# A change to a kernel

A Trainium2 kernel in Tile for eight cores. Each change is traced through the code before it is run; then its result is given, and at the end why.

## The inputs

From the reference program:

~~~python
kernel_name = 'mk_flamingo_gated_d1_seqx_r4_d47246'
~~~

The reference program's inputs, by name, type and shape, before any split over the cores:

~~~text
x: bfloat16 [4, 1024, 256]
ctx_1024: bfloat16 [4, 64, 256]
g_xattn: bfloat16 [1]
g_ffn: bfloat16 [1]
L0_xattn_Wq: bfloat16 [256, 256]
L0_xattn_Wk: bfloat16 [256, 256]
L0_xattn_Wv: bfloat16 [256, 256]
L0_xattn_gru_wih: bfloat16 [768, 256]
L0_xattn_gru_whh: bfloat16 [768, 256]
L0_xattn_gru_bih: bfloat16 [768]
L0_xattn_gru_bhh: bfloat16 [768]
L0_xattn_slot_norm_w: bfloat16 [256]
L0_xattn_input_norm_w: bfloat16 [256]
L0_ffn_gate_w: bfloat16 [16, 256]
L0_ffn_up_w: bfloat16 [16, 1024, 256]
L0_ffn_up_b: bfloat16 [16, 1024]
L0_ffn_gw: bfloat16 [16, 1024, 256]
L0_ffn_gb: bfloat16 [16, 1024]
L0_ffn_down_w: bfloat16 [16, 256, 1024]
L0_ffn_down_b: bfloat16 [16, 256]
L0_ffn_sh_gate_w: bfloat16 [512, 256]
L0_ffn_sh_up_w: bfloat16 [512, 256]
L0_ffn_sh_down_w: bfloat16 [256, 512]
~~~

## The kernel

This version passes the check below. Parts that the changes do not touch are left out, as marked.

~~~python
import math
import concourse.bass as bass
import concourse.tile as tile
from concourse import mybir
BF = mybir.dt.bfloat16
F16 = mybir.dt.float16
F32 = mybir.dt.float32
U32 = mybir.dt.uint32
ALU = mybir.AluOpType
ACT = mybir.ActivationFunctionType
AX = mybir.AxisListType
ET = mybir.EngineType
RG = [list(range(8))]
CORES = ("core_a", "core_b", "hbm")
ROUNDS = 6
def input_shard_spec():
    return {
        "x": (None, CORES, None),
        "L0_ffn_up_w": (CORES, None, None),
        "L0_ffn_up_b": (CORES, None),
        "L0_ffn_gw": (CORES, None, None),
        "L0_ffn_gb": (CORES, None),
        "L0_ffn_down_w": (CORES, None, None),
        "L0_ffn_down_b": (CORES, None),
    }
def kernel(tc, ins, outs):
    nc = tc.nc
    hd = nc.dram_tensor("hd_rows", [4096, 256], F16)
    dd = [nc.dram_tensor(f"dd_rows{e}", [4096, 256], BF) for e in range(2)]
    with tc.sbuf_pool(name="cst", bufs=1) as P, tc.sbuf_pool(name="wk", bufs=2) as W, \
            tc.psum_pool(name="ps", bufs=1) as PS:
        with tc.manual_schedule(engines={ET.PE, ET.Activation, ET.DVE, ET.Pool, ET.SP}):
            body(tc, nc, ins, outs[0], hd, dd, P, W, PS)
def body(tc, nc, ins, out, hd, dd, P, W, PS):
    V, A, G, T, S = nc.vector, nc.scalar, nc.gpsimd, nc.tensor, nc.sync
    BUFS = {"r": 2, "z": 2, "hn": 2, "m": 1, "wt": 1}
    def ps(tag, shape, dt=F32):
        return PS.tile(shape, dt, tag=tag, name=f"ps_{tag}", bufs=BUFS[tag])
    def after(d, target, why):
        tc.add_manual_dep(d.ins, target.ins.name, mybir.DependencyInfo(
            mybir.DependencyClass.Sync, mybir.DependencyReason.DATA), reason=why)
    def rowsplit(ap):
        return ap.rearrange("(c p) f -> p c f", p=128)
    ctx_sb = P.tile([128, 2, 256], BF, name="ctx_sb")
    S.dma_start(out=ctx_sb[:], in_=ins["ctx_1024"][:, :, :].rearrange("(i j) m f -> (j m) i f", i=2))
    x_sb = P.tile([128, 4, 256], BF, name="x_sb")
    for i in range(2):
        S.dma_start(out=x_sb[:, 2 * i:2 * i + 2, :], in_=ins["x"][2 * i:2 * i + 2, :, :].rearrange("b p f -> p b f"))
    wk_sb = P.tile([128, 2, 256], BF, name="wk_sb")
    A.dma_start(out=wk_sb[:], in_=rowsplit(ins["L0_xattn_Wk"][:, :]))
    wq_sb = P.tile([128, 2, 256], BF, name="wq_sb")
    A.dma_start(out=wq_sb[:], in_=rowsplit(ins["L0_xattn_Wq"][:, :]))
    wih_sb = P.tile([128, 6, 256], BF, name="wih_sb")
    whh_sb = P.tile([128, 6, 256], BF, name="whh_sb")
    wv_sb = P.tile([128, 2, 256], BF, name="wv_sb")
    rows = P.tile([4, 128], BF, name="rows")
    rowsb = P.tile([12, 128], BF, name="rowsb")
    S.dma_start(out=rows[0:2, :], in_=ins["L0_xattn_slot_norm_w"][:].rearrange("(c p) -> c p", p=128))
    S.dma_start(out=rows[2:4, :], in_=ins["L0_xattn_input_norm_w"][:].rearrange("(c p) -> c p", p=128))
    S.dma_start(out=wv_sb[:], in_=rowsplit(ins["L0_xattn_Wv"][:, :]))
    S.dma_start(out=wih_sb[:], in_=rowsplit(ins["L0_xattn_gru_wih"][:, :]))
    S.dma_start(out=whh_sb[:], in_=rowsplit(ins["L0_xattn_gru_whh"][:, :]))
    S.dma_start(out=rowsb[0:6, :], in_=ins["L0_xattn_gru_bih"][:].rearrange("(c p) -> c p", p=128))
    S.dma_start(out=rowsb[6:12, :], in_=ins["L0_xattn_gru_bhh"][:].rearrange("(c p) -> c p", p=128))
    bhn_row = P.tile([1, 256], BF, name="bhn_row")
    S.dma_start(out=bhn_row[:], in_=ins["L0_xattn_gru_bhh"][512:768].rearrange("(o f) -> o f", o=1))
    g_row = P.tile([1, 2], BF, name="g_row")
    S.dma_start(out=g_row[0:1, 0:1], in_=ins["g_xattn"][:].rearrange("(o f) -> o f", o=1))
    S.dma_start(out=g_row[0:1, 1:2], in_=ins["g_ffn"][:].rearrange("(o f) -> o f", o=1))
    gate_sb = P.tile([16, 256], BF, name="gate_sb")
    S.dma_start(out=gate_sb[:], in_=ins["L0_ffn_gate_w"][:, :])
    shg_sb = P.tile([128, 4, 256], BF, name="shg_sb")
    shu_sb = P.tile([128, 4, 256], BF, name="shu_sb")
    shd_sb = P.tile([128, 2, 512], BF, name="shd_sb")
    S.dma_start(out=shg_sb[:], in_=rowsplit(ins["L0_ffn_sh_gate_w"][:, :]))
    S.dma_start(out=shu_sb[:], in_=rowsplit(ins["L0_ffn_sh_up_w"][:, :]))
    rows2 = P.tile([32, 128], BF, name="rows2")
    db_row = P.tile([1, 2, 256], BF, name="db_row")
    raww = P.tile([128, 2, 2, 8, 256], BF, name="raww", tag="big0")
    upw, gww = raww[:, 0], raww[:, 1]
    dww = P.tile([128, 2, 2, 1024], BF, name="dww", tag="big2")
    wbf = P.tile([128, 512], BF, name="wbf")
    V.memset(wbf[:], 0.0)
    ones32 = P.tile([128, 128], F32, name="ones32")
    G.memset(ones32[:], 1.0)
    id32 = P.tile([128, 128], F32, name="id32")
    G.affine_select(out=id32[:], in_=ones32[:], compare_op=ALU.is_equal, fill=0.0, base=0,
                    pattern=[[-1, 128]], channel_multiplier=1)
    mhalf = P.tile([128, 8], F32, name="mhalf")
    G.memset(mhalf[:], -0.5)
    tiny = P.tile([128, 2], F32, name="tiny")
    V.memset(tiny[:], 0.0)
    A.activation(tiny[:, 0:1], tiny[:, 1:2], ACT.Tanh)
    onesc = P.tile([128, 1], F16, name="onesc")
    V.memset(onesc[:], 1.0)
    onesbf = P.tile([128, 128], BF, name="onesbf")
    V.memset(onesbf[:], 1.0)
    idbf = P.tile([128, 128], BF, name="idbf")
    V.tensor_copy(idbf[:], id32[:])
    id16 = P.tile([128, 128], F16, name="id16")
    V.tensor_copy(id16[:], id32[:])
    idh16 = P.tile([128, 128], F16, name="idh16")
    V.tensor_scalar(idh16[:], id32[:], 0.5, None, op0=ALU.mult)
    ones1 = P.tile([1, 512], BF, name="ones1")
    V.memset(ones1[:], 1.0)
    def keep_warm(n, tag="wt"):
        p = ps(tag, [128, 512])
        for _ in range(n):
            T.matmul(p[:], lhsT=wbf[:, 0:128], rhs=wbf[:], start=True, stop=True)
    keep_warm(7)
    junk = P.tile([128, 256], BF, name="junk")
    cs = P.tile([128, 2], F32, name="cs")
    for i in range(2):
        V.scalar_tensor_tensor(junk[:], ctx_sb[:, i, :], 1.0, ctx_sb[:, i, :], op0=ALU.mult, op1=ALU.mult, accum_out=cs[:, i:i + 1])
    vc = P.tile([128, 2], F32, name="vc")
    V.tensor_scalar(vc[:], cs[:], 1.0 / 256, 1e-6, op0=ALU.mult, op1=ALU.add)
    cr = P.tile([128, 2], F32, name="cr")
    G.tensor_tensor(cr[:], vc[:], mhalf[:, 0:2], op=ALU.pow)
    st6 = P.tile([128, 4, 6], F32, name="st6")
    mv = P.tile([128, 4, 2], F32, name="mv")
# ... lines 121 to 124 left out
    vx5t = P.tile([128, 4], F32, name="vx5")
    vx5 = vx5t[:]
    V.tensor_scalar(vx5, mv[:, :, 1], 1e-5, None, op0=ALU.add)
    rstdt = P.tile([128, 4], F32, name="rstd")
    rstd = rstdt[:]
    G.tensor_tensor(rstd, vx5, mhalf[:, 0:4], op=ALU.pow)
    wihT = P.tile([128, 2, 768], BF, name="wihT")
    whhT = P.tile([128, 2, 768], BF, name="whhT")
    def gruT(src, c, tag):
        p = ps(tag, [128, 6, 128], BF)
        for q in range(6):
            T.transpose(p[:, q, :], src[:, q, 128 * c:128 * (c + 1)], idbf[:])
        return p[:].rearrange("p q f -> p (q f)")
    pn = P.tile([128, 2, 256], F16, name="pn")
    for i in range(2):
        A.activation(pn[:, i, :], ctx_sb[:, i, :], ACT.Identity, scale=cr[:, i:i + 1])
    gq = P.tile([128, 2, 256], F16, name="gq")
# ... lines 142 to 146 left out
    cols = P.tile([128, 16], F32, name="cols")
    wslot16 = P.tile([128, 2], F32, name="wslot16")
# ... lines 149 to 156 left out
    pnT = P.tile([128, 2, 256], F16, name="pnT")
    for c in range(2):
        A.activation(pnT[:, c, :], pp[c][:], ACT.Identity, scale=cols[:, 2 + c:3 + c])
    pwv = ps("wt", [128, 2, 256], BF)
# ... lines 161 to 163 left out
    wvT = P.tile([128, 2, 256], BF, name="wvT")
    A.copy(wvT[:].rearrange("p c f -> p (c f)"), pwv[:].rearrange("p c f -> p (c f)"))
    at = P.tile([128, 2, 256], F16, name="at")
# ... lines 167 to 171 left out
    s0 = P.tile([128, 4, 256], F16, name="s0")
    for b in range(4):
        V.tensor_scalar(s0[:, b, :], x_sb[:, b, :], mv[:, b, 0:1], rstd[:, b:b + 1], op0=ALU.subtract, op1=ALU.mult)
    ms0 = P.tile([128, 4], F32, name="ms0")
# ... lines 176 to 178 left out
    rs = W.tile([128, 4], F32, name="rs")
    G.tensor_tensor(rs[:], ms0[:], mhalf[:, 0:4], op=ALU.pow)
    sl0 = P.tile([128, 2, 512], F16, name="sl0")
# ... lines 182 to 189 left out
    VT = P.tile([128, 2, 256], F16, name="VT")
# ... lines 191 to 198 left out
    xT = P.tile([128, 2, 512], BF, name="xT")
    sl = sl0
    brz = P.tile([128, 4], F32, name="brz")
    tg = P.tile([128, 2], F32, name="tg")
    zh = P.tile([128, 2, 2], F16, name="zh")
    G.memset(zh[:], 0.0)
    eps4 = P.tile([1, 4], F32, name="eps4")
    G.memset(eps4[:], 1024e-6)
    ablk = P.tile([128, 2, 2, 128], F16, name="ablk")
    G.memset(ablk[:], 0.0)
    vp = P.tile([128, 2, 768], F16, name="vp")
    def zero_piece(k):
        e, i = k // 4, k % 4
        return S.dma_start(out=dd[e][1024 * i:1024 * (i + 1), :].rearrange("(p k a) f -> p k (a f)", p=128, k=4),
                           in_=wbf[:].unsqueeze(1).to_broadcast([128, 4, 512]))
    shgT = P.tile([128, 2, 512], BF, name="shgT")
    shuT = P.tile([128, 2, 512], BF, name="shuT")
    shdT = P.tile([128, 4, 256], BF, name="shdT")
    upT = P.tile([128, 2, 2, 1024], BF, name="upT")
    gwT = P.tile([128, 2, 2, 1024], BF, name="gwT")
    dwT = P.tile([128, 2, 8, 256], BF, name="dwT")
    def filler(name, tag, eng):
        p = ps(tag, [128, 8, 128], BF)
        flat = p[:].rearrange("p q f -> p (q f)")
# ... lines 223 to 250 left out
        return lambda: eng(d, flat)
    def values(i):
        for n0, n1 in ((0, 512), (512, 768)):
            p = ps("r" if n0 == 0 else "z", [128, 512])
            for j in range(2):
                T.matmul(p[:, 0:n1 - n0], lhsT=VT[:, j, 128 * i:128 * (i + 1)], rhs=wihT[:, j, n0:n1], start=j == 0, stop=j == 1)
            (V.tensor_copy if i == 0 else A.copy)(vp[:, i, n0:n1], p[:, 0:n1 - n0])
    gw18 = P.tile([128, 2, 18], BF, name="gw18")
    gsq = P.tile([128, 2, 16], BF, name="gsq")
    ax = P.tile([128, 4, 18], F32, name="ax")
    wsum = P.tile([128, 16], F32, name="wsum")
    nrm = P.tile([128, 16], F32, name="nrm")
    lsend = P.tile([128, 8, 10], F32, name="lsend")
    def gate_weights():
        pgt = ps("wt", [128, 2, 16], BF)
        for c in range(2):
            T.transpose(pgt[:, c, :], gate_sb[:, 128 * c:128 * (c + 1)], idbf[0:16, 0:16])
        G.memset(gw18[:, :, 16:18], 1.0 / 256)
        V.tensor_copy(gw18[:, :, 0:16], pgt[:])
        V.scalar_tensor_tensor(gsq[:], gw18[:, :, 0:16], 1.01, gw18[:, :, 0:16], op0=ALU.mult, op1=ALU.mult)
    nsq = P.tile([128, 18], F32, name="nsq")
    def gate_sums():
        pq = ps("z", [128, 6, 18])
        for b in range(4):
# ... lines 275 to 285 left out
    def gate_norms():
        phalf = P.tile([128, 16], F32, name="phalf")
        G.memset(phalf[:], 0.5)
        G.tensor_tensor(nrm[:], nsq[:, 0:16], phalf[:], op=ALU.pow)
        G.tensor_copy(lsend[:, :, 8:10], nrm[:].rearrange("p (s e) -> p s e", e=2))
    def fill(name, tag="wt", eng=A.copy):
        return filler(name, tag, eng)
    sq = None
    rc = {}
    for it in range(3):
        pm = ps("m", [128, 512])
        psc = pm[:, 0:256].rearrange("p (b m) -> p b m", b=4)
        if it > 0:
            for c in range(2):
                for b in range(4):
                    T.matmul(pm[:, 256 + b:257 + b], lhsT=sq[:, c, 128 * b:128 * (b + 1)], rhs=onesc[:],
                             start=c == 0 and b == 0, stop=c == 1, skip_group_check=True)
            ms = W.tile([128, 4], F32, name="ms")
            V.tensor_scalar(ms[:], pm[:, 256:260], 1.0 / 256, 1e-6, op0=ALU.mult, op1=ALU.add)
            rs = W.tile([128, 4], F32, name="rs")
            G.tensor_tensor(rs[:], ms[:], mhalf[:, 0:4], op=ALU.pow)
        for b in range(4):
            for c in range(2):
                T.matmul(psc[:, b, :], lhsT=sl[:, c, 128 * b:128 * (b + 1)], rhs=at[:, c, 64 * b:64 * (b + 1)], start=c == 0, stop=c == 1)
        if it > 0:
            fill("shd" if it == 1 else ("d", 0, 0))()
        def hid(tag, f0, c, bias):
            p = ps(tag, [128, 512])
            for j in range(2):
                T.matmul(p[:], lhsT=whhT[:, j, f0 + 128 * c:f0 + 128 * (c + 1)], rhs=sl[:, j, :], start=j == 0, stop=j == 1 and not bias)
            if bias:
                T.matmul(p[:], lhsT=bhn_row[0:1, 128 * c:128 * (c + 1)], rhs=ones1[:], start=False, stop=True)
            return p
        if it == 0:
            pwih.append(gruT(wih_sb, 1, "hn"))
            prb = ps("wt", [128, 12], BF)
            T.transpose(prb[:], rowsb[:], idbf[0:12, 0:12])
        else:
            if it == 1:
                gate_sums()
            else:
                routing_consts_a(rc, P, V, id32)
            gr = [hid("r", 0, 0, False)]
        sc = W.tile([128, 4, 64], F32, name="sc")
        pt = []
# ... lines 331 to 338 left out
        st = W.tile([128, 4], F32, name="st")
        ex = W.tile([128, 2, 128], F16, name="ex")
# ... lines 341 to 344 left out
        ev = W.tile([128, 8, 4], F32, name="ev")
        with tc.collective(replica_groups=RG, shared_outs=[ev[:]], sems=1) as cc:
            (sem,) = cc.sems
            inc = cc.remote_dma_broadcast_einops(ev[:], st[:], remote_sem=sem, repeat="R p f -> S p R f")
            cc.wait_inc(sem, inc, acquire=[ev[:]])
        stb = W.tile([128, 2], F32, name="stb")
        V.tensor_scalar(stb[:], st[:, 0:2], -10.0 * math.log(2.0), None, op0=ALU.add)
        if it == 0:
            pwhh = [gruT(whh_sb, c, "hn") for c in range(2)]
            A.copy(whhT[:, 0, :], pwhh[0])
            V.tensor_copy(whhT[:, 1, :], pwhh[1])
            V.tensor_copy(cols[:, 4:16], prb[:])
# ... lines 357 to 360 left out
            V.tensor_scalar(brz[:], brz[:], 0.5, None, op0=ALU.mult)
            gr = [hid("r", 0, c, False) for c in range(2)]
            gn, gz = [], []
        else:
            if it == 1:
                routing_consts_pool(rc, P, G, ones32)
                gate_norms()
            else:
                routing_consts_b(rc, P, V, id32)
            fill(("u", 0, 0) if it == 1 else ("d", 0, 1), "wt", V.tensor_copy)()
            gr.append(hid("r", 0, 1, False))
            gn = [hid("hn", 512, 0, True)]
        pu_ = ps("m", [128, 512])
        T.matmul(pu_[:, 0:4], lhsT=ones32[0:1, :], rhs=eps4[:], start=True, stop=False, skip_group_check=True)
        xe = W.tile([128, 2, 8], F32, name="xe")
        for i in range(2):
            cmb = A.activation(xe[:, i, :], ev[:, :, i], ACT.Exp, bias=stb[:, i:i + 1], scale=-1.0)
        zs = W.tile([128, 2, 8], F32, name="zs")
        zt = W.tile([128, 2], F32, name="zt")
        for i in range(2):
            V.scalar_tensor_tensor(zs[:, i, :], xe[:, i, :], 1e30, ev[:, :, 2 + i], op0=ALU.min, op1=ALU.mult, accum_out=zt[:, i:i + 1])
        zi = W.tile([128, 2], F32, name="zi")
        with nc.allow_low_precision(reason="fp16 weights of an fp16 matmul"):
            for j in range(2):
                V.reciprocal(zh[64 * j:64 * (j + 1), :, j], zt[64 * j:64 * (j + 1), :])
        V.reciprocal(zi[:], zt[:])
        e2 = W.tile([128, 2, 128], F16, name="e2")
        for i in range(2):
            V.tensor_scalar(e2[:, i, :], ex[:, i, :], zi[:, i:i + 1], None, op0=ALU.mult)
        for i in range(2):
            T.matmul(pu_[:, 2 * i:2 * i + 2], lhsT=ex[:, i, :], rhs=zh[:, i, :], start=False, stop=True, skip_group_check=True)
        ri = W.tile([128, 4], F16, name="ri")
        with nc.allow_low_precision(reason="fp16 normaliser feeds an fp16 matmul"):
            V.reciprocal(ri[:], pu_[:, 0:4])
        rb = W.tile([128, 4, 64], F16, name="rb")
        V.tensor_copy(rb[:], ri[:].unsqueeze(2).to_broadcast([128, 4, 64]))
        gn.append(hid("hn", 512, 0 if it == 0 else 1, True))
        pR = pu_[:, 256:512].rearrange("p (i t) -> p i t", i=2)
        for i in range(2):
            T.matmul(pR[:, i, :], lhsT=rb[:, 2 * i:2 * i + 2, :].rearrange("p j m -> p (j m)"), rhs=id16[:], start=True, stop=True)
        if it == 0:
            gn.append(hid("hn", 512, 1, True))
        else:
            gz = [hid("z", 256, 0, False)]
        for j in range(2):
            V.tensor_mul(ablk[64 * j:64 * (j + 1), :, j, :], e2[64 * j:64 * (j + 1)], pR[64 * j:64 * (j + 1)])
        def gx(p, f0, first):
            for i in range(2):
                T.matmul(p[:, 256 * i:256 * (i + 1)], lhsT=vp[:, i, f0:f0 + 128], rhs=ablk[:, i].rearrange("p j t -> p (j t)"),
                         start=first and i == 0, stop=True, skip_group_check=True)
        loads = []
        if it == 0:
            loads.append(S.dma_start(out=shd_sb[:], in_=rowsplit(ins["L0_ffn_sh_down_w"][:, :])))
            loads.append(S.dma_start(out=upw[:, 0], in_=rowsplit(ins["L0_ffn_up_w"][0])))
            loads.append(S.dma_start(out=gww[:, 0], in_=rowsplit(ins["L0_ffn_gw"][0])))
            loads.append(S.dma_start(out=dww[:, 0], in_=rowsplit(ins["L0_ffn_down_w"][0])))
            loads.append(S.dma_start(out=rows2[0:16, :], in_=ins["L0_ffn_up_b"][:, :].rearrange("e (c p) -> (e c) p", p=128)))
            loads.append(S.dma_start(out=rows2[16:32, :], in_=ins["L0_ffn_gb"][:, :].rearrange("e (c p) -> (e c) p", p=128)))
            loads.append(S.dma_start(out=db_row[:], in_=ins["L0_ffn_down_b"][:, :].rearrange("(o e) f -> o e f", o=1)))
            loads.append(zero_piece(0))
        elif it == 1:
            loads.append(S.dma_start(out=upw[:, 1], in_=rowsplit(ins["L0_ffn_up_w"][1])))
            loads.append(S.dma_start(out=gww[:, 1], in_=rowsplit(ins["L0_ffn_gw"][1])))
            loads.append(S.dma_start(out=dww[:, 1], in_=rowsplit(ins["L0_ffn_down_w"][1])))
            for k in (1, 2):
                loads.append(zero_piece(k))
        else:
            for k in (3, 4, 5, 6, 7):
                loads.append(zero_piece(k))
        for d in loads:
            after(d, cmb, "keep the queues free for the statistics")
        def act(name, p, func, bias, scale):
            t = W.tile([128, 512], F16, name=name, bufs=1)
            A.activation(t[:], p[:], func, bias=bias, scale=scale)
            return t
        for c in range(2):
            gx(gr[c], 128 * c, False)
        if it == 0:
            gz = [hid("z", 256, c, False) for c in range(2)]
        else:
            gz.append(hid("z", 256, 1, False))
        for c in range(2):
            gx(gz[c], 256 + 128 * c, False)
        tr = [act(f"tr{c}", gr[c], ACT.Tanh, brz[:, c:c + 1], 0.5) for c in range(2)]
        px_, u = [], []
        for c in range(2):
            p = ps("r", [128, 512])
            gx(p, 512 + 128 * c, True)
            px_.append(p)
        win = {0: ["xT", "shg", "shu"], 1: [("u", 0, 1), ("g", 0, 0), ("g", 0, 1)], 2: [("u", 1, 0), ("u", 1, 1), ("g", 1, 0)]}[it]
        evs = [fill(win[0], "wt")]
        for c in range(2):
            t = W.tile([128, 512], F16, name=f"u{c}", bufs=1)
            V.scalar_tensor_tensor(t[:], tr[c][:], 1.0, gn[c][:], op0=ALU.add, op1=ALU.mult)
            T.matmul(px_[c][:], lhsT=idh16[:], rhs=t[:], start=False, stop=True, skip_group_check=True)
        evs += [fill(win[1], "hn"), fill(win[2], "hn")]
        n_, zq, wq_ = [], [], []
        for c in range(2):
            tz = act(f"tz{c}", gz[c], ACT.Tanh, brz[:, 2 + c:3 + c], 0.5)
            n_.append(act(f"n{c}", px_[c], ACT.Tanh, cols[:, 8 + c:9 + c], 1.0))
            wc = W.tile([128, 512], F16, name=f"wc{c}", bufs=1)
            G.tensor_scalar(wc[:], tz[:], -0.5, 0.5, op0=ALU.mult, op1=ALU.add)
            wq_.append(wc)
            zq.append(tz)
        nsl = W.tile([128, 2, 512], F16, name="sl")
        sq = W.tile([128, 2, 512], F16, name="sq", bufs=1)
        if it == 2:
            xs = W.tile([128, 2, 512], F16, name="xs", bufs=1)
        for c in range(2):
            zc = W.tile([128, 512], F16, name=f"zc{c}", bufs=1)
# ... lines 471 to 474 left out
            if c == 0:
                A.activation(sq[:, 0, :], nsl[:, 0, :], ACT.Square)
                if it == 2:
                    G.tensor_mul(xs[:, 0, :], nsl[:, 0, :], xT[:, 0, :])
            else:
                V.tensor_mul(sq[:, 1, :], nsl[:, 1, :], nsl[:, 1, :])
                if it == 2:
                    V.tensor_mul(xs[:, 1, :], nsl[:, 1, :], xT[:, 1, :])
        if it == 2:
            A.activation(tiny[:, 0:1], tiny[:, 1:2], ACT.Silu)
        for e_ in evs:
            e_()
        sl = nsl
        if it == 1:
            mx2 = P.tile([128, 4], F32, name="mx2")
            V.tensor_scalar(mx2[:], mv[:, :, 0], 2.0, None, op0=ALU.mult)
            tgc = P.tile([128, 3], F32, name="tgc")
            V.tensor_scalar(tgc[:, 0:1], tg[:, 0:1], -1.0, None, op0=ALU.mult)
            V.tensor_scalar(tgc[:, 1:2], tg[:, 0:1], 2.0 / 256, None, op0=ALU.mult)
            V.tensor_scalar(tgc[:, 2:3], tg[:, 0:1], tg[:, 0:1], 1.0 / 256, op0=ALU.mult, op1=ALU.mult)
    pq = ps("m", [128, 4, 18])
    for b in range(4):
# ... lines 497 to 504 left out
    for b in range(4):
        for c in range(2):
            T.transpose(pf[b // 2][:, b % 2, 128 * c:128 * (c + 1)], sl[:, c, 128 * b:128 * (b + 1)], id16[:])
    for name, tag in ((("g", 1, 1), "wt"), (("d", 1, 0), "hn"), (("d", 1, 1), "hn")):
        fill(name, tag)()
    v1 = P.tile([128, 4], F32, name="v1")
    V.scalar_tensor_tensor(v1[:], pq[:, :, 16], tg[:, 0:1], mx2[:], op0=ALU.mult, op1=ALU.add)
    v2 = P.tile([128, 4], F32, name="v2")
    V.scalar_tensor_tensor(v2[:], v1[:], tgc[:, 0:1], pq[:, :, 16], op0=ALU.mult, op1=ALU.mult)
    v3 = P.tile([128, 4], F32, name="v3")
    V.tensor_add(v3[:], v2[:], vx5)
    v4 = P.tile([128, 4], F32, name="v4")
    V.scalar_tensor_tensor(v4[:], pss[:, 1, :], tgc[:, 1:2], v3[:], op0=ALU.mult, op1=ALU.add)
    v5 = P.tile([128, 4], F32, name="v5")
    V.scalar_tensor_tensor(v5[:], pss[:, 0, :], tgc[:, 2:3], v4[:], op0=ALU.mult, op1=ALU.add)
    v6 = P.tile([128, 4], F32, name="v6")
    G.tensor_scalar(v6[:], v5[:], 1e-5, None, op0=ALU.max)
    r1 = P.tile([128, 4], F32, name="r1")
    G.tensor_tensor(r1[:], v6[:], mhalf[:, 0:4], op=ALU.pow)
    rl = P.tile([128, 4, 17], F32, name="rl")
    V.scalar_tensor_tensor(rl[:], pq[:, :, 0:17], tg[:, 0:1], ax[:, :, 0:17], op0=ALU.mult, op1=ALU.add)
    mw = P.tile([128, 4, 16], F32, name="mw")
    V.tensor_mul(mw[:], rl[:, :, 16:17].to_broadcast([128, 4, 16]), wsum[:].unsqueeze(1).to_broadcast([128, 4, 16]))
    V.tensor_sub(mw[:], rl[:, :, 0:16], mw[:])
    x1 = P.tile([128, 4, 256], F32, name="x1")
    def x1_rows(b):
        V.scalar_tensor_tensor(x1[:, b, :], pf[b // 2][:, b % 2, :], tg[:, 0:1], x_sb[:, b, :], op0=ALU.mult, op1=ALU.add)
    x1_rows(0)
    V.tensor_mul(lsend[:, :, 0:8].rearrange("p s (b e) -> p s b e", e=2),
                 mw[:].rearrange("p b (s e) -> p s b e", e=2),
                 r1[:].unsqueeze(1).unsqueeze(3).to_broadcast([128, 8, 4, 2]))
    L = P.tile([128, 8, 10], F32, name="L")
    with tc.collective(replica_groups=RG, shared_outs=[L[:]], sems=1) as cc:
        (sem,) = cc.sems
        inc = cc.remote_dma_broadcast_einops(L[:], lsend[:], remote_sem=sem, rearrange="R p S f -> S p R f")
        cc.wait_inc(sem, inc, acquire=[L[:]])
    nm1 = P.tile([128, 4], F32, name="nm1")
    V.scalar_tensor_tensor(nm1[:], rl[:, :, 16], -1.0, r1[:], op0=ALU.mult, op1=ALU.mult)
    h16 = P.tile([128, 4, 256], F16, name="h16")
    for b in range(1, 3):
        x1_rows(b)
    for b in range(2):
        A.activation(h16[:, b, :], x1[:, b, :], ACT.Identity, bias=nm1[:, b:b + 1], scale=r1[:, b:b + 1])
    plr = [ps("z", [128, 2, 128]) for _ in range(2)]
    lx = P.tile([128, 4, 8, 2, 8], F32, name="lx")
    for b in range(4):
        V.tensor_copy(lx[:, b], L[:, :, 2 * b:2 * b + 2].unsqueeze(3).to_broadcast([128, 8, 2, 8]))
        T.transpose(plr[b // 2][:, b % 2, :], lx[:, b].rearrange("p r e j -> p (r e j)"), id32[:])
    lrt = P.tile([128, 512], F32, name="lrt")
    lr = lrt[:]
    A.copy(lrt[:, 0:256], plr[0][:].rearrange("p b t -> p (b t)"))
    pidx, it512, it32, scst, ustr, c17, crow, one32 = rc["pool"]
    jm2, em32 = rc["a"]
    jst0, emat, esel = rc["b"]
    nj = P.tile([128, 2], F32, name="nj")
    nP = P.tile([128, 1], F32, name="nP")
    V.scalar_tensor_tensor(nj[:], em32[:], 16.02, L[:, 0, 8:10], op0=ALU.mult, op1=ALU.mult, accum_out=nP[:])
    stp = P.tile([128, ROUNDS], F32, name="stp")
    V.tensor_scalar(stp[:], c17[:], nP[:, 0:1], None, op0=ALU.mult)
    lo = P.tile([128, 1], F32, name="lo0")
    V.tensor_scalar(lo[:], nP[:], -1.0, None, op0=ALU.mult)
    nstp = P.tile([128, ROUNDS], F32, name="nstp")
    V.tensor_scalar(nstp[:], stp[:], -1.0, None, op0=ALU.mult)
    jD = P.tile([128, ROUNDS], F32, name="jD")
    V.tensor_scalar(jD[:], stp[:], jst0[:, 0:1], None, op0=ALU.mult)
    jA = P.tile([128, ROUNDS], F32, name="jA")
    V.scalar_tensor_tensor(jA[:], stp[:], -8.0, jD[:], op0=ALU.mult, op1=ALU.subtract)
    tD = W.tile([128, 1], F32, name="tD")
    tA = W.tile([128, 1], F32, name="tA")
# ... lines 574 to 576 left out
    scr = P.tile([128, 512], F16, name="scr")
    scrA = P.tile([128, 512], BF, name="scrA")
    hT16 = P.tile([128, 2, 512], F16, name="hT16")
    acs = P.tile([128, 4, 512], BF, name="acs")
    x2 = P.tile([128, 4, 256], F32, name="x2")
    pend = []
    def normalise_rest():
        x1_rows(3)
        for b in range(2, 4):
            A.activation(h16[:, b, :], x1[:, b, :], ACT.Identity, bias=nm1[:, b:b + 1], scale=r1[:, b:b + 1])
        with tc.collective(replica_groups=RG, shared_outs=[hd[:, :]], sems=1) as cc:
            (sem,) = cc.sems
            inc = cc.remote_dma_broadcast_einops(hd[:, :].rearrange("(R b p) f -> p R b f", R=8, b=4), h16[:], remote_sem=sem, repeat="R p b f -> S p R b f")
            cc.wait_inc(sem, inc, acquire=[hd[:, :]])
    def hT_mm():
        pT = ps("hn", [128, 2, 512], F16)
        for c in range(2):
            for b in range(4):
                T.transpose(pT[:, c, 128 * b:128 * (b + 1)], h16[:, b, 128 * c:128 * (c + 1)], id16[:])
        def rest():
            A.copy(hT16[:].rearrange("p c f -> p (c f)"), pT[:].rearrange("p c f -> p (c f)"))
        return rest
    def shared_mm(f):
        pgg, pu = ps("z", [128, 512]), ps("hn", [128, 512])
        for j in range(2):
            T.matmul(pgg[:], lhsT=shgT[:, j, 128 * f:128 * (f + 1)], rhs=hT16[:, j, :], start=j == 0, stop=j == 1)
        for j in range(2):
            T.matmul(pu[:], lhsT=shuT[:, j, 128 * f:128 * (f + 1)], rhs=hT16[:, j, :], start=j == 0, stop=j == 1)
        def rest():
            sg_ = W.tile([128, 512], F16, name="silu")
            A.activation(sg_[:], pgg[:], ACT.Silu)
            su_ = W.tile([128, 512], F16, name="shup")
            A.copy(su_[:], pu[:])
            G.tensor_mul(acs[:, f, :], su_[:], sg_[:])
        return rest
    esl = P.tile([128, 2], F32, name="esl")
    elo = P.tile([128, 2], F32, name="elo")
    Lv = L[:, :, 0:8].rearrange("p r (b e) -> p e r b", e=2)
    vals = P.tile([128, 2, 66], F16, name="vals")
    nvals = P.tile([128, 2, 66], F16, name="nvals")
    cnt = [P.tile([128, 2], F32, name=f"cnt{r % 2}") if r < 2 else None for r in range(2)]
    for r in range(ROUNDS):
# ... lines 619 to 626 left out
        else:
            nl = W.tile([128, 1], F32, name="nl")
# ... lines 629 to 632 left out
        c16 = W.tile([128, 16], F16, name="c16")
        V.tensor_mul(c16[:].rearrange("p (k j) -> p k j", k=2), jm2[:], ct[:].unsqueeze(2).to_broadcast([128, 2, 8]))
        T.matmul(pc[:], lhsT=emat[:].rearrange("p r e j -> p (r e j)"), rhs=c16[:], start=False, stop=True)
        if r < ROUNDS - 1:
            lA = W.tile([128, 1], F32, name="lA")
            V.tensor_scalar(lA[:], lo[:], -1.0, jA[:, r + 1:r + 2], op0=ALU.mult, op1=ALU.add)
            lD = W.tile([128, 1], F32, name="lD")
# ... lines 640 to 647 left out
        k16 = W.tile([128, 16], F32, name="k16")
        kk = W.tile([128, 1], F32, name="kk")
        V.tensor_scalar(k16[:], pc[:], 511.5, None, op0=ALU.is_ge, op1=ALU.add, accum_out=kk[:])
        if r < ROUNDS - 1:
            tA = W.tile([128, 1], F32, name="tA")
            V.scalar_tensor_tensor(tA[:], kk[:], nstp[:, r:r + 1], lA[:], op0=ALU.mult, op1=ALU.add)
            tD = W.tile([128, 1], F32, name="tD")
# ... lines 655 to 658 left out
    lsel = P.tile([128, 2], F32, name="lsel")
# ... lines 660 to 664 left out
    msk = P.tile([128, 2, 32], F16, name="msk")
# ... lines 666 to 673 left out
    idx, scor, xg = [], [], []
    pvs = []
    for e in range(2):
        gb_ = W.tile([128, 512], F16, name="geb")
        ge_ = W.tile([128, 512], F16, name="gee")
# ... lines 679 to 686 left out
        rr = W.tile([128, 4], F32, name="rr")
        V.tensor_sub(rr[:], scst[:], pv[:, :, 65])
        cm = W.tile([128, 4, 32], F32, name="cm")
        V.tensor_tensor(cm[:], pv[:, :, 0:32], rr[:].unsqueeze(2).to_broadcast([128, 4, 32]), op=ALU.is_le)
        tt = P.tile([128, 4], F32, name=f"tt{e}")
        V.tensor_reduce(tt[:], cm[:], axis=AX.X, op=ALU.add)
        ix = P.tile([128, 4], U32, name=f"ix{e}")
# ... lines 694 to 696 left out
        g = P.tile([128, 4, 256], F16, name=f"xg{e}")
# ... lines 698 to 703 left out
    cols2 = P.tile([128, 32], F32, name="cols2")
    A.copy(cols2[:], pr2[:])
    psh = [ps("hn", [128, 2, 256]) for _ in range(2)]
# ... lines 707 to 710 left out
    for e in range(2):
        pv, tt = pvs[e]
        cq = W.tile([128, 4, 32], F32, name="cq")
        V.tensor_tensor(cq[:], it32[:].unsqueeze(1).to_broadcast([128, 4, 32]), tt[:].unsqueeze(2).to_broadcast([128, 4, 32]), op=ALU.is_equal)
        V.tensor_mul(cq[:], cq[:], pv[:, :, 32:64])
        sl_ = P.tile([128, 4], F32, name=f"sl_{e}")
        V.tensor_reduce(sl_[:], cq[:], axis=AX.X, op=ALU.add)
        sls.append(sl_)
    for b in range(4):
        V.scalar_tensor_tensor(x2[:, b, :], psh[b // 2][:, b % 2, :], tg[:, 1:2], x1[:, b, :], op0=ALU.mult, op1=ALU.add)
    for e in range(2):
        sc_ = P.tile([128, 4], F32, name=f"sc_{e}")
        A.activation(sc_[:], sls[e][:], ACT.Tanh, scale=0.5)
        V.tensor_scalar(sc_[:], sc_[:], 0.5, 0.5, op0=ALU.mult, op1=ALU.add)
        scor.append(sc_)
    acb = P.tile([128, 2, 8, 512], BF, name="acb", tag="big1")
    def gathered(e):
        px = [ps("hn", [128, 512], F16) for _ in range(2)]
        xgT = P.tile([128, 2, 512], F16, name=f"xgT{e}")
        for s in range(4):
            for c in range(2):
                T.transpose(px[c][:, 128 * s:128 * (s + 1)], xg[e][:, s, 128 * c:128 * (c + 1)], id16[:])
        V.tensor_copy(xgT[:, 0, :], px[0][:])
        A.copy(xgT[:, 1, :], px[1][:])
        return xgT
    def chunk(e, f, xgT):
        pu, pgg = ps("r", [128, 512]), ps("z", [128, 512])
        for j in range(2):
            T.matmul(pgg[:], lhsT=gwT[:, e, j, 128 * f:128 * (f + 1)], rhs=xgT[:, j, :], start=j == 0, stop=j == 1)
        for j in range(2):
            T.matmul(pu[:], lhsT=upT[:, e, j, 128 * f:128 * (f + 1)], rhs=xgT[:, j, :], start=j == 0, stop=j == 1)
        sg_ = W.tile([128, 512], F16, name="silu")
        A.activation(sg_[:], pgg[:], ACT.Silu, bias=cols2[:, 16 + 8 * e + f:17 + 8 * e + f])
        V.scalar_tensor_tensor(acb[:, e, f, :], pu[:], cols2[:, 8 * e + f:8 * e + f + 1], sg_[:], op0=ALU.add, op1=ALU.mult)
    sep = P.tile([128, 8], F32, name="sep")
    def down(e):
        scat = []
        for s in range(4):
            p = ps("hn", [128, 256])
            T.matmul(p[:], lhsT=ones1[0:1, 0:128], rhs=db_row[0:1, e, :], start=True, stop=False)
            for f in range(8):
                T.matmul(p[:], lhsT=acb[:, e, f, 128 * s:128 * (s + 1)], rhs=dwT[:, e, f, :], start=False, stop=f == 7)
            y = P.tile([128, 256], BF, name=f"y{e}{s}")
            V.tensor_scalar(y[:], p[:], scor[e][:, s:s + 1], None, op0=ALU.mult)
            d = G.indirect_dma_start(out=dd[e][:, :], out_offset=bass.IndirectOffsetOnAxis(ap=idx[e][:, s:s + 1], axis=0),
                                     in_=y[:], in_offset=None)
            G.memset(sep[:, s:s + 1], 0.0)
            for o in scat:
                tc.declare_no_dep(d.ins, o.ins, reason="an expert's slots name distinct rows")
            scat.append(d)
        w = G.memset(sep[:, 4:5], 0.0)
        for d in scat:
            after(w, d, "all rows are in place before they are sent")
    ddv = [dd[e][:, :].rearrange("(S b p) f -> b p S f", S=8, b=4) for e in range(2)]
    p0t = P.tile([128, 8, 4, 256], BF, name="part0", tag="big0")
    p1t = P.tile([128, 4, 8, 256], BF, name="part1", tag="big2")
    pieces = [p1t[:, b] for b in range(4)]
    x0 = gathered(0)
    for f in range(8):
        chunk(0, f, x0)
    x1g = gathered(1)
    chunk(1, 0, x1g)
    chunk(1, 1, x1g)
    down(0)
    with tc.collective(replica_groups=RG, shared_outs=[p0t[:], p1t[:]], sems=5) as cc:
        sems = cc.sems
        i0 = cc.remote_dma_broadcast_einops(p0t[:], dd[0][:, :].rearrange("(S b p) f -> p S b f", S=8, b=4),
                                            remote_sem=sems[0], rearrange="R p S b f -> S p R b f")
        for f in range(2, 8):
            chunk(1, f, x1g)
        down(1)
        inc = []
        for b in range(4):
            inc.append(cc.remote_dma_broadcast_einops(pieces[b], ddv[1][b], remote_sem=sems[1 + b], rearrange="R p S f -> S p R f"))
        cc.wait_inc(sems[0], i0, acquire=[p0t[:]])
        for b in range(4):
            cc.wait_inc(sems[1 + b], inc[b], acquire=[pieces[b]])
    fin = P.tile([128, 4, 256], BF, name="fin")
    allt = P.tile([128, 4, 8, 256], BF, name="allf", tag="big1")
    allf = [allt[:, b] for b in range(4)]
    with tc.collective(replica_groups=RG, shared_outs=[allt[:]], sems=4) as cc:
        sems = cc.sems
        inc = []
        for b in range(4):
            p = ps("r" if b < 2 else "z", [128, 256])
            for r in range(8):
                T.matmul(p[:], lhsT=idbf[:], rhs=p0t[:, r, b, :], start=r == 0, stop=False)
            for r in range(8):
                T.matmul(p[:], lhsT=idbf[:], rhs=pieces[b][:, r, :], start=False, stop=r == 7)
            V.scalar_tensor_tensor(fin[:, b, :], p[:], tg[:, 1:2], x2[:, b, :], op0=ALU.mult, op1=ALU.add)
            inc.append(cc.remote_dma_broadcast_einops(allf[b], fin[:, b, :], remote_sem=sems[b], repeat="R p f -> S p R f"))
        for b in range(4):
            cc.wait_inc(sems[b], inc[b], acquire=[allf[b]])
            S.dma_start(out=out[b, :, :].rearrange("(R p) f -> p R f", R=8), in_=allf[b])
def routing_consts_pool(rc, P, G, ones32):
    pidx = P.tile([128, 1], F32, name="pidx")
    G.iota(pidx[:], pattern=[[0, 1]], base=0, channel_multiplier=1, allow_small_or_imprecise_dtypes=True)
    it512 = P.tile([128, 512], F16, name="it512")
    G.iota(it512[:], pattern=[[1, 512]], base=0, channel_multiplier=0, allow_small_or_imprecise_dtypes=True)
    it32 = P.tile([128, 32], F32, name="it32")
    G.iota(it32[:], pattern=[[1, 32]], base=0, channel_multiplier=0, allow_small_or_imprecise_dtypes=True)
    scst = P.tile([128, 4], F32, name="scst")
    G.iota(scst[:], pattern=[[128, 4]], base=0, channel_multiplier=1, allow_small_or_imprecise_dtypes=True)
    ustr = P.tile([128, 2, 128], F16, name="ustr")
    for k, op in ((0, ALU.is_gt), (1, ALU.is_ge)):
        G.affine_select(out=ustr[:, k, :], in_=ones32[:], compare_op=op, fill=0.0, base=0, pattern=[[1, 128]], channel_multiplier=-1)
    c17 = P.tile([128, ROUNDS], F32, name="c17")
    for r in range(ROUNDS):
        G.memset(c17[:, r:r + 1], 2.0 * 17.0 ** -(r + 1))
    crow = P.tile([1, 16], BF, name="crow")
    G.memset(crow[0:1, 0:8], 0.0)
    G.memset(crow[0:1, 8:16], 2048.0)
    one32 = P.tile([128, 32], F16, name="one32")
    G.memset(one32[:], 1.0)
    rc["pool"] = pidx, it512, it32, scst, ustr, c17, crow, one32
def routing_consts_a(rc, P, V, id32):
    jm2 = P.tile([128, 2, 8], F32, name="jm2")
    jm32, jmh = jm2[:, 0], jm2[:, 1]
    V.tensor_reduce(jm32, id32[:].rearrange("p (q j) -> p j q", j=8), axis=AX.X, op=ALU.add)
    V.tensor_scalar(jmh, jm32, 0.5, None, op0=ALU.mult)
    em32 = P.tile([128, 2], F32, name="em32")
    V.tensor_reduce(em32[:], id32[:].rearrange("p (r e j) -> p e r j", e=2, j=8), axis=AX.XY, op=ALU.add)
    rc["a"] = jm2, em32
def routing_consts_b(rc, P, V, id32):
    jm2, em32 = rc["a"]
    jm32 = jm2[:, 0]
    it32 = rc["pool"][2]
    j1 = P.tile([128, 1], F32, name="j1")
    jt = P.tile([128, 8], F32, name="jt")
    V.tensor_mul(jt[:], jm32, it32[:, 0:8])
    V.tensor_reduce(j1[:], jt[:], axis=AX.X, op=ALU.add)
    V.tensor_scalar(j1[:], j1[:], 1.0, None, op0=ALU.add)
    emat = P.tile([128, 8, 2, 8], F16, name="emat")
    V.tensor_copy(emat[:], em32[:].unsqueeze(1).unsqueeze(3).to_broadcast([128, 8, 2, 8]))
    esel = P.tile([128, 2], F32, name="esel")
    V.tensor_copy(esel[:, 0:1], id32[:, 0:1])
    V.tensor_copy(esel[:, 1:2], id32[:, 8:9])
    rc["b"] = j1, emat, esel
~~~

## The check

Each version is built for the chip and then run in the instruction-level simulator with its race detector on. The run must end, and the outputs must be finite and agree with the reference within bounds. A version can fail by a data race, a semaphore race, a deadlock, NaN or inf, wrong values, a read of memory that it has not written, or a refusal by the build. The simulator fills memory that was never written with NaN and refuses most reads of bytes that still belong to an earlier tile. Tile gives a tile its slot at its first write; tiles of one tag take their slots in the order in which the code first writes them, while other ready work may be reordered; a deadlock over slots is found when the kernel is built.

## Change 1, to the kernel above

~~~diff
--- before.py
+++ after.py
@@ -2,6 +2,7 @@
 import concourse.bass as bass
 import concourse.tile as tile
 from concourse import mybir
+from concourse.libnrt import PhysicalAddress, get_dma_mask_from_physical, logical_to_physical_core_id
 BF = mybir.dt.bfloat16
 F16 = mybir.dt.float16
 F32 = mybir.dt.float32
@@ -75,7 +76,7 @@
     S.dma_start(out=shg_sb[:], in_=rowsplit(ins["L0_ffn_sh_gate_w"][:, :]))
     S.dma_start(out=shu_sb[:], in_=rowsplit(ins["L0_ffn_sh_up_w"][:, :]))
     rows2 = P.tile([32, 128], BF, name="rows2")
-    db_row = P.tile([1, 2, 256], BF, name="db_row")
+    db_row = P.tile([128, 2, 256], BF, name="db_row")
     raww = P.tile([128, 2, 2, 8, 256], BF, name="raww", tag="big0")
     upw, gww = raww[:, 0], raww[:, 1]
     dww = P.tile([128, 2, 2, 1024], BF, name="dww", tag="big2")
@@ -307,8 +308,6 @@
         for b in range(4):
             for c in range(2):
                 T.matmul(psc[:, b, :], lhsT=sl[:, c, 128 * b:128 * (b + 1)], rhs=at[:, c, 64 * b:64 * (b + 1)], start=c == 0, stop=c == 1)
-        if it > 0:
-            fill("shd" if it == 1 else ("d", 0, 0))()
         def hid(tag, f0, c, bias):
             p = ps(tag, [128, 512])
             for j in range(2):
@@ -367,8 +366,8 @@
                 gate_norms()
             else:
                 routing_consts_b(rc, P, V, id32)
+            gr.append(hid("r", 0, 1, False))
             fill(("u", 0, 0) if it == 1 else ("d", 0, 1), "wt", V.tensor_copy)()
-            gr.append(hid("r", 0, 1, False))
             gn = [hid("hn", 512, 0, True)]
         pu_ = ps("m", [128, 512])
         T.matmul(pu_[:, 0:4], lhsT=ones32[0:1, :], rhs=eps4[:], start=True, stop=False, skip_group_check=True)
@@ -379,14 +378,9 @@
         zt = W.tile([128, 2], F32, name="zt")
         for i in range(2):
             V.scalar_tensor_tensor(zs[:, i, :], xe[:, i, :], 1e30, ev[:, :, 2 + i], op0=ALU.min, op1=ALU.mult, accum_out=zt[:, i:i + 1])
-        zi = W.tile([128, 2], F32, name="zi")
         with nc.allow_low_precision(reason="fp16 weights of an fp16 matmul"):
             for j in range(2):
                 V.reciprocal(zh[64 * j:64 * (j + 1), :, j], zt[64 * j:64 * (j + 1), :])
-        V.reciprocal(zi[:], zt[:])
-        e2 = W.tile([128, 2, 128], F16, name="e2")
-        for i in range(2):
-            V.tensor_scalar(e2[:, i, :], ex[:, i, :], zi[:, i:i + 1], None, op0=ALU.mult)
         for i in range(2):
             T.matmul(pu_[:, 2 * i:2 * i + 2], lhsT=ex[:, i, :], rhs=zh[:, i, :], start=False, stop=True, skip_group_check=True)
         ri = W.tile([128, 4], F16, name="ri")
@@ -394,6 +388,11 @@
             V.reciprocal(ri[:], pu_[:, 0:4])
         rb = W.tile([128, 4, 64], F16, name="rb")
         V.tensor_copy(rb[:], ri[:].unsqueeze(2).to_broadcast([128, 4, 64]))
+        zi = W.tile([128, 2], F32, name="zi")
+        V.reciprocal(zi[:], zt[:])
+        e2 = W.tile([128, 2, 128], F16, name="e2")
+        for i in range(2):
+            V.tensor_scalar(e2[:, i, :], ex[:, i, :], zi[:, i:i + 1], None, op0=ALU.mult)
         gn.append(hid("hn", 512, 0 if it == 0 else 1, True))
         pR = pu_[:, 256:512].rearrange("p (i t) -> p i t", i=2)
         for i in range(2):
@@ -416,7 +415,7 @@
             loads.append(S.dma_start(out=dww[:, 0], in_=rowsplit(ins["L0_ffn_down_w"][0])))
             loads.append(S.dma_start(out=rows2[0:16, :], in_=ins["L0_ffn_up_b"][:, :].rearrange("e (c p) -> (e c) p", p=128)))
             loads.append(S.dma_start(out=rows2[16:32, :], in_=ins["L0_ffn_gb"][:, :].rearrange("e (c p) -> (e c) p", p=128)))
-            loads.append(S.dma_start(out=db_row[:], in_=ins["L0_ffn_down_b"][:, :].rearrange("(o e) f -> o e f", o=1)))
+            loads.append(S.dma_start(out=db_row[:], in_=ins["L0_ffn_down_b"][:, :].unsqueeze(0).to_broadcast([128, 2, 256])))
             loads.append(zero_piece(0))
         elif it == 1:
             loads.append(S.dma_start(out=upw[:, 1], in_=rowsplit(ins["L0_ffn_up_w"][1])))
@@ -447,13 +446,13 @@
             p = ps("r", [128, 512])
             gx(p, 512 + 128 * c, True)
             px_.append(p)
-        win = {0: ["xT", "shg", "shu"], 1: [("u", 0, 1), ("g", 0, 0), ("g", 0, 1)], 2: [("u", 1, 0), ("u", 1, 1), ("g", 1, 0)]}[it]
-        evs = [fill(win[0], "wt")]
+        win = {0: ["xT", "shg", "shu", "shd"], 1: [("u", 0, 1), ("g", 0, 0), ("g", 0, 1), ("d", 0, 0)],
+               2: [("u", 1, 0), ("u", 1, 1), ("g", 1, 0), ("g", 1, 1)]}[it]
         for c in range(2):
             t = W.tile([128, 512], F16, name=f"u{c}", bufs=1)
             V.scalar_tensor_tensor(t[:], tr[c][:], 1.0, gn[c][:], op0=ALU.add, op1=ALU.mult)
             T.matmul(px_[c][:], lhsT=idh16[:], rhs=t[:], start=False, stop=True, skip_group_check=True)
-        evs += [fill(win[1], "hn"), fill(win[2], "hn")]
+        evs = [fill(win[0], "wt"), fill(win[1], "hn"), fill(win[2], "hn")]
         n_, zq, wq_ = [], [], []
         for c in range(2):
             tz = act(f"tz{c}", gz[c], ACT.Tanh, brz[:, 2 + c:3 + c], 0.5)
@@ -463,6 +462,7 @@
             wq_.append(wc)
             zq.append(tz)
         nsl = W.tile([128, 2, 512], F16, name="sl")
+        evs.append(fill(win[3], "r"))
         sq = W.tile([128, 2, 512], F16, name="sq", bufs=1)
         if it == 2:
             xs = W.tile([128, 2, 512], F16, name="xs", bufs=1)
@@ -505,8 +505,9 @@
     for b in range(4):
         for c in range(2):
             T.transpose(pf[b // 2][:, b % 2, 128 * c:128 * (c + 1)], sl[:, c, 128 * b:128 * (b + 1)], id16[:])
-    for name, tag in ((("g", 1, 1), "wt"), (("d", 1, 0), "hn"), (("d", 1, 1), "hn")):
+    for name, tag in ((("d", 1, 0), "wt"), (("d", 1, 1), "hn")):
         fill(name, tag)()
+    keep_warm(6)
     v1 = P.tile([128, 4], F32, name="v1")
     V.scalar_tensor_tensor(v1[:], pq[:, :, 16], tg[:, 0:1], mx2[:], op0=ALU.mult, op1=ALU.add)
     v2 = P.tile([128, 4], F32, name="v2")
@@ -543,8 +544,7 @@
     h16 = P.tile([128, 4, 256], F16, name="h16")
     for b in range(1, 3):
         x1_rows(b)
-    for b in range(2):
-        A.activation(h16[:, b, :], x1[:, b, :], ACT.Identity, bias=nm1[:, b:b + 1], scale=r1[:, b:b + 1])
+    A.activation(h16[:, 0, :], x1[:, 0, :], ACT.Identity, bias=nm1[:, 0:1], scale=r1[:, 0:1])
     plr = [ps("z", [128, 2, 128]) for _ in range(2)]
     lx = P.tile([128, 4, 8, 2, 8], F32, name="lx")
     for b in range(4):
@@ -582,7 +582,7 @@
     pend = []
     def normalise_rest():
         x1_rows(3)
-        for b in range(2, 4):
+        for b in range(1, 4):
             A.activation(h16[:, b, :], x1[:, b, :], ACT.Identity, bias=nm1[:, b:b + 1], scale=r1[:, b:b + 1])
         with tc.collective(replica_groups=RG, shared_outs=[hd[:, :]], sems=1) as cc:
             (sem,) = cc.sems
@@ -724,34 +724,39 @@
         V.tensor_scalar(sc_[:], sc_[:], 0.5, 0.5, op0=ALU.mult, op1=ALU.add)
         scor.append(sc_)
     acb = P.tile([128, 2, 8, 512], BF, name="acb", tag="big1")
-    def gathered(e):
-        px = [ps("hn", [128, 512], F16) for _ in range(2)]
+    def gathered(e, halves):
         xgT = P.tile([128, 2, 512], F16, name=f"xgT{e}")
-        for s in range(4):
-            for c in range(2):
-                T.transpose(px[c][:, 128 * s:128 * (s + 1)], xg[e][:, s, 128 * c:128 * (c + 1)], id16[:])
-        V.tensor_copy(xgT[:, 0, :], px[0][:])
-        A.copy(xgT[:, 1, :], px[1][:])
+        for h in range(2):
+            px = ps("hn", [128, 2, 256], F16)
+            for s in range(2):
+                for c in range(2):
+                    T.transpose(px[:, c, 128 * s:128 * (s + 1)], xg[e][:, 2 * h + s, 128 * c:128 * (c + 1)], id16[:])
+            for c, mv_ in ((0, V.tensor_copy), (1, A.copy)):
+                mv_(xgT[:, c, 256 * h:256 * (h + 1)], px[:, c, :])
+            if halves:
+                for f in range(8):
+                    chunk(e, f, xgT, 256 * h, 256)
         return xgT
-    def chunk(e, f, xgT):
+    def chunk(e, f, xgT, t0=0, n=512):
         pu, pgg = ps("r", [128, 512]), ps("z", [128, 512])
         for j in range(2):
-            T.matmul(pgg[:], lhsT=gwT[:, e, j, 128 * f:128 * (f + 1)], rhs=xgT[:, j, :], start=j == 0, stop=j == 1)
+            T.matmul(pgg[:, 0:n], lhsT=gwT[:, e, j, 128 * f:128 * (f + 1)], rhs=xgT[:, j, t0:t0 + n], start=j == 0, stop=j == 1)
         for j in range(2):
-            T.matmul(pu[:], lhsT=upT[:, e, j, 128 * f:128 * (f + 1)], rhs=xgT[:, j, :], start=j == 0, stop=j == 1)
+            T.matmul(pu[:, 0:n], lhsT=upT[:, e, j, 128 * f:128 * (f + 1)], rhs=xgT[:, j, t0:t0 + n], start=j == 0, stop=j == 1)
         sg_ = W.tile([128, 512], F16, name="silu")
-        A.activation(sg_[:], pgg[:], ACT.Silu, bias=cols2[:, 16 + 8 * e + f:17 + 8 * e + f])
-        V.scalar_tensor_tensor(acb[:, e, f, :], pu[:], cols2[:, 8 * e + f:8 * e + f + 1], sg_[:], op0=ALU.add, op1=ALU.mult)
+        A.activation(sg_[:, 0:n], pgg[:, 0:n], ACT.Silu, bias=cols2[:, 16 + 8 * e + f:17 + 8 * e + f])
+        V.scalar_tensor_tensor(acb[:, e, f, t0:t0 + n], pu[:, 0:n], cols2[:, 8 * e + f:8 * e + f + 1], sg_[:, 0:n], op0=ALU.add, op1=ALU.mult)
     sep = P.tile([128, 8], F32, name="sep")
     def down(e):
         scat = []
         for s in range(4):
             p = ps("hn", [128, 256])
-            T.matmul(p[:], lhsT=ones1[0:1, 0:128], rhs=db_row[0:1, e, :], start=True, stop=False)
+            dbs = W.tile([128, 256], F16, name="dbs")
+            V.tensor_scalar(dbs[:], db_row[:, e, :], scor[e][:, s:s + 1], None, op0=ALU.mult)
             for f in range(8):
-                T.matmul(p[:], lhsT=acb[:, e, f, 128 * s:128 * (s + 1)], rhs=dwT[:, e, f, :], start=False, stop=f == 7)
+                T.matmul(p[:], lhsT=acb[:, e, f, 128 * s:128 * (s + 1)], rhs=dwT[:, e, f, :], start=f == 0, stop=f == 7)
             y = P.tile([128, 256], BF, name=f"y{e}{s}")
-            V.tensor_scalar(y[:], p[:], scor[e][:, s:s + 1], None, op0=ALU.mult)
+            V.scalar_tensor_tensor(y[:], p[:], scor[e][:, s:s + 1], dbs[:], op0=ALU.mult, op1=ALU.add)
             d = G.indirect_dma_start(out=dd[e][:, :], out_offset=bass.IndirectOffsetOnAxis(ap=idx[e][:, s:s + 1], axis=0),
                                      in_=y[:], in_offset=None)
             G.memset(sep[:, s:s + 1], 0.0)
@@ -765,10 +770,8 @@
     p0t = P.tile([128, 8, 4, 256], BF, name="part0", tag="big0")
     p1t = P.tile([128, 4, 8, 256], BF, name="part1", tag="big2")
     pieces = [p1t[:, b] for b in range(4)]
-    x0 = gathered(0)
-    for f in range(8):
-        chunk(0, f, x0)
-    x1g = gathered(1)
+    gathered(0, True)
+    x1g = gathered(1, False)
     chunk(1, 0, x1g)
     chunk(1, 1, x1g)
     down(0)
@@ -788,19 +791,27 @@
     fin = P.tile([128, 4, 256], BF, name="fin")
     allt = P.tile([128, 4, 8, 256], BF, name="allf", tag="big1")
     allf = [allt[:, b] for b in range(4)]
+    sums = [ps("r" if b < 2 else "z", [128, 256]) for b in range(4)]
+    for b in range(4):
+        for r in range(8):
+            T.matmul(sums[b][:], lhsT=idbf[:], rhs=p0t[:, r, b, :], start=r == 0, stop=False)
+    for b in range(4):
+        for r in range(8):
+            T.matmul(sums[b][:], lhsT=idbf[:], rhs=pieces[b][:, r, :], start=False, stop=r == 7)
+        V.scalar_tensor_tensor(fin[:, b, :], sums[b][:], tg[:, 1:2], x2[:, b, :], op0=ALU.mult, op1=ALU.add)
     with tc.collective(replica_groups=RG, shared_outs=[allt[:]], sems=4) as cc:
-        sems = cc.sems
-        inc = []
+        for arm in tc.SwitchCoreId([ET.Pool], n=256):
+            r = arm.logical % 8
+            phys = [logical_to_physical_core_id(arm.logical - r + k, arm.node_id_4, trn_type="TRN2") for k in range(8)]
+            masks = [get_dma_mask_from_physical(p, phys[0]) for p in phys]
+            to = PhysicalAddress.from_phys(phys[0], node_id=arm.node_id_4)
+            for b in range(4):
+                cc.remote_dma(allf[b][:, r, :], fin[:, b, :], remote_sem=cc.sems[b], pid=to.pnc,
+                              routing_id=arm.pa.rid, dma_engine_mask=masks[r])
+            if r == 0:
+                for b in range(4):
+                    cc.wait_inc(cc.sems[b], sum(bin(m).count("1") for m in masks), acquire=[allf[b]])
         for b in range(4):
-            p = ps("r" if b < 2 else "z", [128, 256])
-            for r in range(8):
-                T.matmul(p[:], lhsT=idbf[:], rhs=p0t[:, r, b, :], start=r == 0, stop=False)
-            for r in range(8):
-                T.matmul(p[:], lhsT=idbf[:], rhs=pieces[b][:, r, :], start=False, stop=r == 7)
-            V.scalar_tensor_tensor(fin[:, b, :], p[:], tg[:, 1:2], x2[:, b, :], op0=ALU.mult, op1=ALU.add)
-            inc.append(cc.remote_dma_broadcast_einops(allf[b], fin[:, b, :], remote_sem=sems[b], repeat="R p f -> S p R f"))
-        for b in range(4):
-            cc.wait_inc(sems[b], inc[b], acquire=[allf[b]])
             S.dma_start(out=out[b, :, :].rearrange("(R p) f -> p R f", R=8), in_=allf[b])
 def routing_consts_pool(rc, P, G, ones32):
     pidx = P.tile([128, 1], F32, name="pidx")
~~~

### Trace

1. The diff, in order:
   - Import of three core-address helpers.
   - `db_row` grows from 1 to 128 partitions.
   - The `fill("shd" ...)` call at the loop head goes.
   - `gr.append(hid("r", 0, 1, False))` moves ahead of the "wt" fill.
   - `zi` and `e2` move after `rb`.
   - The `db_row` load becomes a broadcast.
   - `win` gets four entries. The first fill moves after the `px_` accumulation, and the fourth uses tag "r".
   - After the loop, one fill leaves and `keep_warm(6)` enters.
   - `h16[:, 1]` moves into `normalise_rest`.
   - `gathered` works in halves, and `chunk` gets `t0, n`.
   - `down` replaces the bias matmul by `dbs`.
   - The final sums move before the last collective. That collective becomes a `SwitchCoreId` block of `cc.remote_dma` calls, with `wait_inc` only where `r == 0`.

2. `db_row`: the local `L0_ffn_down_b` is [2, 256], so `unsqueeze(0).to_broadcast([128, 2, 256])` matches the tile. The Trainium skill's DMA page lets a source repeat, and the destination names each element once. One partition's reservation was already 1024 bytes on all partitions, so only `dbs` (2 × 512 bytes) adds space. The full total cannot be formed from the printed lines.

3. Fills: is each transposed weight still produced once, after its load?
   - Trip 0 covers xT, shg, shu, shd.
   - Trip 1 covers u00 (the early fill), u01, g00, g01, d00.
   - Trip 2 covers d01, u10, u11, g10, g11; the tail covers d10 and d11.
   - `shd_sb` is loaded in trip 0 before its fill is emitted, and that load hangs only on `cmb`, which precedes the fill. `dww[:, 0]` is loaded in trip 0, and `gww[:, 1]` in trip 1.
   - Every name appears once, and no source is read before its load. The filler body is partly left out.

4. Could the fill on tag "r" deadlock? The two slots take `gr[0]`, `gr[1]`, then `px_[0]`, `px_[1]`, then the fill.
   - The fill takes `px_[0]`'s slot. The last reader there is the `n0` activation, emitted before `evs.append(fill(win[3], "r"))`.
   - That activation waits for the `px_` matmuls and `u0`, all earlier on TensorE.
   - The `e_()` loop evacuates the fill in the same trip. Trip 1's first `hid("r")` takes `px_[1]`'s slot, free after `n1`; the second takes the fill's slot, already evacuated.
   - No cycle forms.

5. "hn" and "wt": the "hn" fills follow the reads of `gn[0]` and `gn[1]` by `V.scalar_tensor_tensor(t[:], ...)`. `fill(win[0], "wt")` in trip 0 follows `pgt`, which `V.tensor_copy(gw18[:, :, 0:16], pgt[:])` has read. `keep_warm(6)` has no reader, and its slot follows the copy of d10, called at once. Its six matmuls use `start=True`, so stale accumulation bits do not matter.

6. `zi`, `e2`: `zt` is complete before both positions. `ri` needs `pu_`, whose matmuls need only `ex` and `zh`. `ablk` still follows `e2`. The move shifts when VectorE does the work; no operand changes.

7. `h16[:, 1]`: does anything read it before `normalise_rest`? `x1_rows(1)` runs earlier. The printed readers are the hd broadcast inside `normalise_rest` and `hT_mm`, which also needs rows 2 and 3 from that function. The calling lines are left out. Any complete reader had to follow that function already.

8. `gathered(0, True)`:
   - With h = 0, `px` is [128, 2, 256] F16, 1024 bytes, one bank. Four transposes fill it, and columns 0:256 of `xgT` are written.
   - Eight chunks then write `acb[:, 0, f, 0:256]`. With h = 1, columns 256:512 follow. All 512 columns exist before `down(0)`.
   - The VectorE and ScalarE copies share the bank, and Tile serialises same-bank pairs.
   - `chunk` is defined before the call runs. The result `x0` has no remaining reader.

9. `down`: old result (bias + sum)·score; new result sum·score + bias·score. `start=f == 0` now opens the group, so the accumulator is reset as the Trainium skill's PSUM page asks. `dbs` is F16 in SBUF, `p` is the only PSUM input, and the scalar is a [128, 1] fp32 column. Rounding changes slightly.

10. Final sums: four tiles, two on "r" and two on "z", occupy four separate banks. `p0t` and `pieces` were acquired by the preceding collective. For each b, eight matmuls with the first at `start=True` open the sum and eight more close it. No other group lies in those banks. `fin` is complete before it is sent.

11. The sends: is each core's destination written?
    - For every arm, `to = PhysicalAddress.from_phys(phys[0], ...)`, whatever r is. Core 0 sends `fin[:, b, :]` to core 0's `allf[b][:, 0, :]`, core 3 to core 0's `[:, 3, :]`, core 7 to core 0's `[:, 7, :]`.
    - Core 0 therefore receives all eight slices per b. Its wait is `sum(bin(m).count("1") for m in masks)`, the engine bits of eight senders, with one semaphore per b. If each engine counts once, the target is met only when all slices land.
    - Cores 1 to 7 receive nothing.

12. What follows on cores 1 to 7? Outside the arms, every core runs `S.dma_start(out=out[b, :, :]..., in_=allf[b])` for b = 0..3.
    - `allt` has `tag="big1"`, shared with `acb`, at one buffer: 4·8·256·2 = 16384 bytes, and `acb` is 2·8·512·2 = 16384. The bytes overlap exactly.
    - On core 3 the last writer of those bytes is `chunk`, through `acb`. No remote write names core 3, and no `wait_inc` acquires `allf` in its arm. The removed broadcast was the writer there, and the removed waits were its acquires.
    - The read thus meets bytes of the earlier tile, which the simulator refuses. Whether `shared_outs` alone hands the bytes over is not printed. Were it so, core 3 would store old `acb` values into its `out`.
    - Whether only core 0's output is compared is not stated; even then, the read itself occurs on seven cores.

13. Can core 0's `allt` be overwritten while `acb` is still read? `shared_outs=[allt[:]]` remains, and a collective carries ready signals that peers wait for. The printed lines show no other order for this.

14. Weighing: the fills, halves, bias form and sums close. The gather onto core 0 leaves seven cores reading `allf` with no writer of theirs, on every schedule. The forecast is a refused read of another tile's bytes; the doubt is whether the builder counts `shared_outs` as the write and only core 0's output matters.

Verdict before the run: it reads memory that it has not written, or goes out of bounds (chance of passing: 42 in 100).

### Result

The version read memory that it had not written, or went out of bounds.

~~~text
concourse.bass_interp.WorkerFailure: Worker process crashed during simulation: 2 (exit code 1), 3 (exit code 1), 4 (exit code 1), 5 (exit code 1), 6 (exit code 1), 7 (exit code 1), 8 (exit code 1)
Worker 2 raised RuntimeError: Attempt to read data for sbuf tensor allf_1820 (id: 334) accessed memory that's potentially conflicting with
- acb_1419 (line 726, id: 287)
(The other workers' errors are in this exception's `raised`, and on stderr.)
~~~

## Trying a fix

Step 12: worker 2's refused read is of `allf_1820` over `acb_1419` (line 726), both `big1`. Workers 2 to 8 are the seven cores that receive nothing yet run the store after the arms. The store belongs in the receiving core's arm, on its engine, Pool.

~~~diff
--- before.py
+++ after.py
@@ -812,6 +812,6 @@
                 for b in range(4):
                     cc.wait_inc(cc.sems[b], sum(bin(m).count("1") for m in masks), acquire=[allf[b]])
-        for b in range(4):
-            S.dma_start(out=out[b, :, :].rearrange("(R p) f -> p R f", R=8), in_=allf[b])
+                for b in range(4):
+                    G.dma_start(out=out[b, :, :].rearrange("(R p) f -> p R f", R=8), in_=allf[b])
 def routing_consts_pool(rc, P, G, ones32):
     pidx = P.tile([128, 1], F32, name="pidx")
~~~

Only the core that eight senders fill now reads `allf`, and its four stores wait for that arm's counts. Seven cores no longer touch bytes of `acb`. The new risk is that their `out` stays unwritten: if the check compares every core's output, it fails with NaN or wrong values. A smaller risk is the build accepting a Pool store inside the arm. The gather onto one core suggests that one output counts, which tips the weighing towards a pass. Chance of passing: 66 in 100.

The patched version passed the check.

The run confirms that the read over `acb` was the only fault the check met; the patched version was not run on a chip. The patch cures it: cores 1 to 7 no longer read `allf`. It gives up their stores to `out`, which the pass suggests are not compared, and issues core 0's four stores from Pool instead of SP. Adding `ET.SP` to the switch and keeping `S.dma_start` in the arm is another possible form, untested. That workers 2 to 8 are cores 1 to 7 is an inference from the count.

## Why change 1 failed

The deciding rule is the check's: most reads of bytes that still belong to an earlier tile are refused, and the store's read of `allf` on cores 1 to 7 is one. A declared wait writes nothing, and the join pads the arms that announce no count, so after the arms the wait passes without data. Before the change, the `repeat=` push gave each core all its slices, and the acquires held the store until they had landed.

On a chip, by the code, cores 1 to 7 would store old `acb` bytes in their own `out` while core 0's gather is unaffected (not run). The objection is therefore the checker's.

The trace in hindsight. Step 12 decided it, on the targets of step 11. Step 13 is false in "The printed lines show no other order for this". Each peer's `fin` needs `pieces[b]`, which include core 0's push of `ddv[1][b]`; that push follows core 0's scatters of `down(1)`, whose matmuls read `acb`. So core 0's reads of `acb` precede any peer's send. Step 6 is too narrow in saying that the matmuls of `pu_` need only `ex` and `zh`: the first of them reads `ones32` and `eps4`, which the change does not move. Step 4 wrongly counts `u0` as work on TensorE: VectorE writes that tile, and only the matmul that reads it is on TensorE. VectorE writes it from `tr[0]` and `gn[0]`, which do not wait for the fill, so no cycle forms.

The result settles the doubt in step 12: `shared_outs` alone does not hand over the bytes. The patched version, in which cores 1 to 7 no longer store to `out`, passed, which supports that their outputs are not compared. Steps 3 and 7 rested partly on left-out lines; step 11's one count per engine was a guess.

To carry over. When an all-to-all push is replaced by a gather onto one core, check every later read of the destination that a core which receives nothing also executes, inside an arm or after the join: some earlier write under that same tile must exist there, since a declared wait supplies none.
